# A change to a kernel

A Trainium2 kernel in raw Bass. Each change is traced through the code before it is run; then its result is given, and at the end why.

## The inputs

From the reference program:

~~~python
kernel_name = 'mk_seq_postln_d2_jaxref_r8_1ed09e'
~~~

The reference program's inputs, by name, type and shape:

~~~text
L0_attn_x: float32 [2, 1024, 512]
L0_attn_Win: float32 [64, 512]
L0_attn_bin: float32 [64]
L0_attn_ln1_w: float32 [4, 64]
L0_attn_ln1_b: float32 [4, 64]
L0_attn_phz_re: float32 [4, 64]
L0_attn_phz_im: float32 [4, 64]
L0_attn_lc_re: float32 [4, 64]
L0_attn_lc_im: float32 [4, 64]
L0_attn_sc_lin: float32 [4, 64]
L0_attn_ln2_w: float32 [4, 64]
L0_attn_ln2_b: float32 [4, 64]
L0_attn_W1: float32 [4, 256, 64]
L0_attn_b1: float32 [4, 256]
L0_attn_W2: float32 [4, 64, 256]
L0_attn_b2: float32 [4, 64]
L0_attn_lnl_w: float32 [64]
L0_attn_lnl_b: float32 [64]
L0_attn_Wout: float32 [512, 64]
L0_attn_bout: float32 [512]
L0_ffn_weight: float32 [512, 512]
L0_ffn_lora_A: float32 [8, 512, 16]
L0_ffn_lora_B: float32 [8, 16, 512]
L0_ffn_gw1: float32 [32, 512]
L0_ffn_gb1: float32 [32]
L0_ffn_ln_gamma: float32 [32]
L0_ffn_ln_beta: float32 [32]
L0_ffn_gw2: float32 [8, 32]
L0_ffn_gb2: float32 [8]
L1_attn_w_q: float32 [512, 512]
L1_attn_w_k: float32 [512, 512]
L1_attn_w_v: float32 [512, 512]
L1_attn_w_o: float32 [512, 512]
L1_ffn_gate_w: float32 [2048, 512]
L1_ffn_gate_scale: float32 [2048, 1]
L1_ffn_up_w: float32 [2048, 512]
L1_ffn_up_scale: float32 [2048, 1]
L1_ffn_down_w: float32 [512, 2048]
L1_ffn_down_scale: float32 [512, 1]
~~~

## The kernel

This version passes the check below. Parts that the changes do not touch are left out, as marked.

~~~python
import numpy as np
from contextlib import ExitStack
import concourse.bass as bass
from concourse import mybir
from concourse.alu_op_type import AluOpType as ALU
ACT = mybir.ActivationFunctionType
AX = mybir.AxisListType
F32 = mybir.dt.float32
F32R = mybir.dt.float32r
BF16 = mybir.dt.bfloat16
P = 128
B, L, D = 2, 1024, 512
TOK = B * L
KC = D // P
NT = TOK // P
HALF = L // 2
NL, DH, DFF = 4, 64, 256
FC = DFF // DH
NE, ER = 8, 16
NG = 4 * NE
CAPACITY = int(3.0 * TOK / NE)
NH, DK = 32, 16
GH = 4
NGRP = B * NH // GH
KT = L // P
HID = 2048
HC = HID // P
EPS = 1e-5
THRESH = 0.7
C_ID, C_CEN, C_ONE, C_BLK, C_REV = 0, P, 2 * P, 3 * P, 3 * P + 2
C_END = C_REV + NE
(Q_L1W, Q_L1B, Q_RE, Q_IM, Q_LR, Q_LI, Q_SCL, Q_L2W, Q_L2B, Q_B2, Q_BIN, Q_LNW, Q_LNB) = range(0, 52, 4)
Q_B1 = 52
Q_GS = Q_B1 + NL * FC
Q_US = Q_GS + HC
Q_END = Q_US + HC
R_BOUT, R_DS = 0, D
R_GB1 = 2 * D
R_GAM, R_BET, R_GB2 = R_GB1 + NG, R_GB1 + 2 * NG, R_GB1 + 3 * NG
R_END = R_GB2 + NE
class Chain:
    def __init__(self, engine, sem):
        self.engine, self.sem, self.base, self.n = engine, sem, 0, 0
    def step(self, instruction):
        instruction.then_inc(self.sem, 1)
        self.n += 1
        self.engine.wait_ge(self.sem, self.base + self.n)
def build(nc, x_tok, x_feat, win, w1, w2, wout, main_w, ag_w, lora_b, gw2, wqkv, wo, tern, consts, pcol, prow, out):
    ctx = ExitStack()
    with ctx:
        sem = lambda name: ctx.enter_context(nc.semaphore(name))
        sems = lambda name, n=2: [sem(f"{name}{i}") for i in range(n)]
        def sb(stack, name, shape, dt=F32):
            return stack.enter_context(nc.sbuf_tensor(name, shape, dt))
        psum = ctx.enter_context(nc.psum_tensor("psum", [P, 8, 512], F32))
# ... lines 56 to 121 left out
        tern_sb = sb(cd, "tern_sb", [P, 24, L], F32R)
        at = ExitStack()
        qst = [sb(at, f"qst{i}", [P, GH, L], BF16) for i in range(3)]
        kst = [sb(at, f"kst{i}", [P, GH, L], BF16) for i in range(3)]
        vg = [sb(at, f"vg{i}", [P, KT, GH * 2 * DK]) for i in range(3)]
        o_sb = sb(at, "o_sb", [P, L])
        wraw = sb(at, "wraw", [P, L])
        mx = [sb(at, f"mx{i}", [P, GH, KT, 2]) for i in range(2)]
        nm = sb(at, "nm", [P, GH * KT])
        nmh = sb(at, "nmh", [GH * KT, P], BF16)
        nml = sb(at, "nml", [GH * KT, P], BF16)
        pst = ExitStack()
        probs = [sb(pst, f"probs{i}", [P, L]) for i in range(2 * GH)]
# ... lines 135 to 137 left out
        pst.close()
        at.close()
        x3s = ExitStack()
        x3h = sb(x3s, "x3h", [P, KC, TOK], F32R)
# ... lines 142 to 145 left out
        od = [sb(op, f"od{k}", [P, KC, P]) for k in range(4)]
        x3t = [sb(op, f"x3t{k}", [P, D]) for k in range(8)]
        den_sb = od[0]
        op.close()
        ff = ExitStack()
        hh = [sb(ff, f"hh{k}", [P, HALF], F32R) for k in range(2)]
        hl = [sb(ff, f"hl{k}", [P, HALF], F32R) for k in range(2)]
        sg = [sb(ff, f"sg{k}", [P, HALF]) for k in range(2)]
        hid = [sb(ff, f"hid{k}", [P, HALF]) for k in range(2)]
        yt = sb(ff, "yt", [P, 4, D])
        xin = sb(ff, "xin", [P, 4, D])
        ff.close()
        x3s.close()
        cd.close()
        ps_c = [psum[:, s, :] for s in range(2)]
        ps_b = [psum[:, 2 + s, :] for s in range(2)]
        ps_f = [[psum[:, 4 + 2 * s + k, :] for k in range(2)] for s in range(2)]
        ld_const, ld_x, ld_win, ld_wout = sem("ld_const"), sems("ld_x"), sem("ld_win"), sem("ld_wout")
        ld_xres = sem("ld_xres")
        zeroed, ld_w = sem("zeroed"), sem("ld_w")
        dve_chain, pool_chain, act_chain = sem("dve_chain"), sem("pool_chain"), sem("act_chain")
        mag2_ready, invm_ready, mag_ready, decay_ready = sem("mag2_ready"), sem("invm_ready"), sem("mag_ready"), sem("decay_ready")
        tables_ready = sem("tables_ready")
        inproj = sems("inproj")
        h_ready, centered, squared, hc_copied = sems("h_ready"), sems("centered"), sems("squared"), sems("hc_copied")
        var_sums, var_ready, rstd_ready = sems("var_sums"), sems("var_ready"), sems("rstd_ready")
        spread, z_ready, y_ready, yn_ready = sems("spread"), sems("z_ready"), sems("y_ready"), sems("yn_ready")
        im_in_ready, zi_ready, im_p_ready = sems("im_in_ready"), sems("zi_ready"), sems("im_p_ready")
        up_done, g_ready, down_done = sems("up_done"), sems("g_ready"), sems("down_done")
        ld_bw = sem("ld_bw")
        xres_biased = sem("xres_biased")
        proj_done, var4_ready, rstd4_ready, tile_ready = sem("proj_done"), sem("var4_ready"), sem("rstd4_ready"), sem("tile_ready")
        tr_done, xt_ready, lg_done, lg_ready = sem("tr_done"), sem("xt_ready"), sem("lg_done"), sem("lg_ready")
        gvar_ready, grstd_ready, gh_ready, ght_done, ght_ready = (sem(n) for n in ("gvar_ready", "grstd_ready", "gh_ready", "ght_done", "ght_ready"))
        gates_done, gap_ready, gexp_ready, oh_ready, cnt_done = (sem(n) for n in ("gates_done", "gap_ready", "gexp_ready", "oh_ready", "cnt_done"))
        tmpw_ready, wtr_done, tmpwt_ready = sem("tmpw_ready"), sem("wtr_done"), sem("tmpwt_ready")
        bproj_done, added = sem("bproj_done"), sem("added")
        st_x2 = sem("st_x2")
        ld_qkv, hi_ready, r1_ready, mid_ready, lo_ready, qk_done = (sem(n) for n in ("ld_qkv", "hi_ready", "r1_ready", "mid_ready", "lo_ready", "qk_done"))
        v_done, v_ready, vpad_ready = (sem(n) for n in ("v_done", "v_ready", "vpad_ready"))
        st_parts, st_v, ld_abs = sems("st_parts"), sems("st_v"), sems("ld_abs")
        abs_done, abs_sum, abs_all, thr_ready = (sem(n) for n in ("abs_done", "abs_sum", "abs_all", "thr_ready"))
        ld_stack, ld_v, ld_nm = sems("ld_stack", 3), sems("ld_v", 3), sems("ld_nm", 3)
        ones_ready, mx_done, mx_read, nm_ready, nmt_done, nmt_read = (sem(n) for n in ("ones_ready", "mx_done", "mx_read", "nm_ready", "nmt_done", "nmt_read"))
        nmh_ready = sem("nmh_ready")
        score_done, exp_done, pv_done, o_ready, st_o = (sem(n) for n in ("score_done", "exp_done", "pv_done", "o_ready", "st_o"))
        st_nm = sem("st_nm")
        ld_tern = sem("ld_tern")
        tern_chain = sem("tern_chain")
        qk_dram = nc.dram_tensor("qk_dram", [2, 3, B * D, L], BF16).ap()
        v_dram = nc.dram_tensor("v_dram", [NGRP, L, GH * 2 * DK], F32).ap()
        nm_dram = nc.dram_tensor("nm_dram", [2, GH * KT, P], BF16).ap()
        o_dram = nc.dram_tensor("o_dram", [B * D, L], F32).ap()
        den_dram = nc.dram_tensor("den_dram", [B * NH, L], F32).ap()
        x2_dram = nc.dram_tensor("x2_dram", [TOK, D], F32).ap()
        rec_dram = nc.dram_tensor("rec_dram", [B * NH, L], F32).ap()
        x3_dram = nc.dram_tensor("x3_dram", [TOK, D], F32).ap()
        ld_den, den_ready, st_rec = (sem(n) for n in ("ld_den", "den_ready", "st_rec"))
        ld_rb, normed, oproj_done = sem("ld_rb"), sem("normed"), sem("oproj_done")
        ld_od, ld_x2t, st_x3 = sems("ld_od"), sems("ld_x2t"), sem("st_x3")
        x_added, x_stats, x_mv, x_var, x_rstd, x3_ready = (sem(n) for n in ("x_added", "x_stats", "x_mv", "x_var", "x_rstd", "x3_ready"))
        x3_tr, x3h_ready, x3l_ready = sem("x3_tr"), sem("x3h_ready"), sem("x3l_ready")
        gate_up_done, silu_ready, hid_ready, hh_ready, hl_ready = (sem(n) for n in ("gate_up_done", "silu_ready", "hid_ready", "hh_ready", "hl_ready"))
        ffn_done, yt_ready, ld_xin, st_out = sem("ffn_done"), sem("yt_ready"), sem("ld_xin"), sem("st_out")
        f_added, out_ready = sem("f_added"), sem("out_ready")
        Q_PART, K_PART = (0, 0, 1, 0, 2, 1), (0, 1, 0, 2, 0, 1)
        SR = 6 * DK
        UNITS = [(b, w, c) for b in range(B) for c in range(KC) for w in range(2)]
        NU = len(UNITS)
        first_maxima = [(0, m) for m in range(64)] + ["turn"] + [(1, m) for m in range(32)]
        def first_maxima_after(kind, n):
            if kind == "v":
                at, count = 3 * (n - 2), 3
            else:
                at, count = 3 * (NT - 2) + 4 * (n - 2), 4
            return first_maxima[at:at + count] if at >= 0 else []
        score_bank = lambda c, e: (c + e) % 3
        max_bank = lambda c, m: (3, 6, 7)[(c + m) % 3]
        turn_bank = lambda c: max_bank(c + 1, 2)
        qk_banks = lambda u: slice(0, 2) if u % 2 == 0 else slice(4, 6)
        v_bank = lambda t: (2, 5)[t % 2]
        def over_groups(engine, body):
            body(0, 0)
            with engine.Fori(0, (NGRP - 4) // 3) as i:
                for c in range(1, 4):
                    body(i, c)
            for g in range(NGRP - 3, NGRP):
                body(0, g)
        def at_least(engine, semaphore, i, per, c):
            wait_for(engine, semaphore, i * per + c)
        def wait_for(engine, semaphore, count):
            if not isinstance(count, int) or count > 0:
                engine.wait_ge(semaphore, count)
        def ahead(engine):
            engine.wait_ge(ld_const, 48)
        block = ctx.enter_context(nc.Block())
        @block.sync
        def _(sp):
            sp.dma_start(pc[:, :], pcol).then_inc(ld_const, 16)
            sp.dma_start(cst[:, :], consts).then_inc(ld_const, 16)
            sp.dma_start(pr[:, :], prow).then_inc(ld_const, 16)
            sp.dma_start(win_sb[:, :, :], win.rearrange("(k p) d -> p k d", p=P)).then_inc(ld_win, 16)
            xf = x_feat.rearrange("(k p) t -> p k t", p=P)
            for s in range(2):
                for b in range(B):
                    t0 = b * L + s * HALF
                    sp.dma_start(xt[:, :, t0:t0 + HALF], xf[:, :, t0:t0 + HALF]).then_inc(ld_x[s], 16)
            def load_layer(i):
                for b in range(B):
                    r = slice(DH * b, DH * b + DH)
                    sp.dma_start(w1bd[r, :, r], w1[i].rearrange("d (c f) -> d c f", c=FC)).then_inc(ld_w, 16)
                    sp.dma_start(w2bd[r, :, r], w2[i].rearrange("(c f) d -> f c d", c=FC)).then_inc(ld_w, 16)
            sp.wait_ge(zeroed, 4)
            load_layer(0)
            for b in range(B):
                sp.dma_start(wout_sb[DH * b:DH * b + DH, b, :], wout).then_inc(ld_wout, 16)
            sp.dma_start(xres[:, :, :], x_tok.rearrange("(t p) d -> p t d", p=P)).then_inc(ld_xres, 16)
            sp.dma_start(main_sb[:, :, :], main_w.rearrange("(k p) n -> p k n", p=P)).then_inc(ld_bw, 16)
            sp.dma_start(ag_sb[:, :, :], ag_w.rearrange("(k p) n -> p k n", p=P)).then_inc(ld_bw, 16)
            sp.dma_start(lorab_sb[:, :], lora_b).then_inc(ld_bw, 16)
            for t in range(4):
                sp.dma_start(gw2_sb[NG * t:NG * t + NG, t, :], gw2).then_inc(ld_bw, 16)
            with sp.Fori(1, NL) as i:
                for s in range(2):
                    sp.wait_ge(down_done[s], i)
                for b in range(B):
                    r = slice(DH * b, DH * b + DH)
                    sp.dma_start(w1bd[r, :, r], w1[bass.ds(i, 1)].rearrange("o d (c f) -> (o d) c f", c=FC)).then_inc(ld_w, 16)
                    sp.dma_start(w2bd[r, :, r], w2[bass.ds(i, 1)].rearrange("o (c f) d -> (o f) c d", c=FC)).then_inc(ld_w, 16)
            for s in range(2):
                sp.wait_ge(yn_ready[s], NL + 1)
            sp.dma_start(wqkv_sb[:, :, :], wqkv.rearrange("w (k p) n -> p (w k) n", p=P)).then_inc(ld_qkv, 16)
            for q in range(4):
                sp.wait_ge(tile_ready, NT + 4 * q + 4)
                sp.dma_start(x2_dram.rearrange("(t p) d -> p t d", p=P)[:, 4 * q:4 * q + 4, :], xres[:, 4 * q:4 * q + 4, :]).then_inc(st_x2, 16)
            def load_stack(i, c):
                rows = lambda w, n: qk_dram[w, n].rearrange("(g j d) t -> g d j t", j=GH, d=DK)[i * 3 + c] if isinstance(i, int) else \
                    qk_dram[w, n].rearrange("(g j d) t -> g d j t", j=GH, d=DK)[bass.ds(i * 3 + c, 1)].rearrange("o d j t -> (o d) j t")
                for st, w, order in ((qst, 0, Q_PART), (kst, 1, K_PART)):
                    for m, n in enumerate(order):
                        sp.dma_start(st[c % 3][DK * m:DK * m + DK, :, :], rows(w, n)).then_inc(ld_stack[c % 3], 16)
            def load_v(i, c):
                src = v_dram[bass.ds(i * 3 + c, 1)].rearrange("o (k p) n -> p (o k) n", p=P)
                sp.dma_start(vg[c % 3][:, :, :], src).then_inc(ld_v[c % 3], 16)
            def load_nm(i, c):
                at_least(sp, nmt_read, i, 3, c + 1)
                for r, src in ((0, nmh), (1, nml)):
                    sp.dma_start(nm_dram[r], src[:, :]).then_inc(st_nm, 16)
                at_least(sp, st_nm, i, 3 * 32, 32 * (c + 1))
                sp.dma_start(qst[c % 3][SR:SR + 2, :, :].rearrange("r j t -> r (j t)"), nm_dram.rearrange("r p t -> r (p t)")).then_inc(ld_nm[c % 3], 16)
            def store_parts(u):
                b, w, c = UNITS[u]
                sp.wait_ge(lo_ready, u + 1)
                r0 = b * D + P * c
                sp.dma_start(qk_dram[w, :, r0:r0 + P, :].rearrange("n p t -> p n t"), parts[u % 2][:, :, :]).then_inc(st_parts[u % 2], 16)
            def store_v(t):
                sp.wait_ge(v_ready, t + 1)
                b, t0 = t // KT, t % KT * P
                dst = v_dram[b * NGRP // B:(b + 1) * NGRP // B, t0:t0 + P, :].rearrange("g p n -> p g n")
                sp.dma_start(dst, vpad[t % 2][:, :, :].rearrange("p (g j) e -> p g (j e)", j=GH)).then_inc(st_v[t % 2], 16)
# ... lines 306 to 324 left out
            def store_o(i, c):
                at_least(sp, o_ready, i, 3, c + 1)
                for j in range(GH):
                    r0 = (i * 3 + c) * (GH * DK) + DK * j
                    sp.dma_start(o_dram[bass.ds(r0, DK), :], o_sb[2 * DK * j:2 * DK * j + DK, :]).then_inc(st_o, 16)
                    sp.dma_start(den_dram[bass.ds((i * 3 + c) * GH + j, 1), :], o_sb[2 * DK * j + DK:2 * DK * j + DK + 1, :]).then_inc(st_o, 16)
            def group(i, c):
                last = isinstance(i, int) and 3 * i + c + 2 >= NGRP
                if not last:
                    at_least(sp, score_done, i, 192, 64 * c)
                    load_stack(i, c + 2)
                if not (isinstance(i, int) and 3 * i + c == 0):
                    store_o(i, c - 1)
                if not last:
                    at_least(sp, pv_done, i, 48, 16 * c)
                    load_v(i, c + 2)
                if not (isinstance(i, int) and 3 * i + c + 1 >= NGRP):
                    load_nm(i, c + 1)
# ... lines 343 to 375 left out
            def store_x3(q):
                for k in range(4):
                    t, slot = 4 * q + k, 4 * (q % 2) + k
                    sp.wait_ge(x3_ready, t + 1)
                    sp.dma_start(x3_dram[P * t:P * t + P, :], x3t[slot][:, :]).then_inc(st_x3, 16)
# ... lines 381 to 388 left out
            def write_out(n):
                wait_for(sp, f_added, n * 4)
                sp.dma_start(xin[:, :, :], x3_dram.rearrange("(n k p) d -> p n k d", p=P, k=4)[:, bass.ds(n, 1)].rearrange("p o k d -> p (o k) d")).then_inc(ld_xin, 16)
                for k in range(4):
                    sp.wait_ge(out_ready, n * 4 + k + 1)
                    sp.dma_start(out[bass.ds(n * HALF + k * P, P), :], yt[:, k, :]).then_inc(st_out, 16)
# ... lines 395 to 399 left out
        def _(pool):
# ... lines 401 to 404 left out
            def ln_rstd(n, s):
                pool.wait_ge(var_ready[s], n + 1)
                nc.gpsimd.tensor_tensor(rstd8[s][:, :], var8[s][:, :], mhalf[:, 0:8], ALU.pow).then_inc(rstd_ready[s], 1)
# ... lines 408 to 427 left out
            def rstd_tiles(r):
                for q in range(4):
                    sl = slice(4 * q, 4 * q + 4)
                    pool.wait_ge(var4_ready, 4 * r + q + 1)
                    nc.gpsimd.tensor_tensor(rstd[:, sl], varr[:, sl], mhalf[:, sl], ALU.pow).then_inc(rstd4_ready, 1)
# ... lines 433 to 450 left out
            for c in range(24):
                w = c // 8
                pool.dma_start(wraw[:, :], tern[c]).then_inc(ld_tern, 16)
                pool.wait_ge(ld_tern, 16 * c + 16)
                pch.step(nc.gpsimd.tensor_scalar(tern_sb[:, c, :], wraw[:, :], thr[:, w:w + 1], None, ALU.is_gt))
                pch.step(nc.gpsimd.tensor_scalar(wraw[:, :], wraw[:, :], nthr[:, w:w + 1], None, ALU.is_lt))
                pch.step(nc.gpsimd.tensor_tensor(tern_sb[:, c, :], tern_sb[:, c, :].bitcast(F32), wraw[:, :], ALU.subtract))
            for r, applied in ((0, x3_ready), (4, out_ready)):
# ... lines 459 to 470 left out
            def ln_square(n, s):
                act.wait_ge(centered[s], n + 1)
                nc.scalar.activation(sq[s][:, :], ps_c[s], ACT.Square).then_inc(squared[s], 1)
                nc.scalar.activation(hc[s][:, :], ps_c[s], ACT.Copy).then_inc(hc_copied[s], 1)
# ... lines 475 to 498 left out
            def evac_x(n, t):
                act.wait_ge(tr_done, n + 1)
                nc.scalar.activation(x1t[:, :, P * t:P * t + P], psum[:, 4 + n % 2, :].rearrange("p (k t) -> p k t", k=KC), ACT.Copy).then_inc(xt_ready, 1)
# ... lines 502 to 520 left out
            def abs_chunk(c):
                act.wait_ge(ld_abs[c % 2], 16 * (c // 2) + 16)
                nc.scalar.activation(wabs[:, c % 2, :], wabs[:, c % 2, :], ACT.Abs, accum_out=absum[:, c:c + 1]).then_inc(abs_done, 1)
            def hi_part(u):
                act.wait_ge(qk_done, u + 1)
                if u >= 2:
                    act.wait_ge(st_parts[u % 2], 16 * (u // 2))
                nc.scalar.activation(parts[u % 2][:, 0, :], psum[:, qk_banks(u), :].rearrange("p a t -> p (a t)"), ACT.Copy).then_inc(hi_ready, 1)
            def mid_part(u):
                act.wait_ge(r1_ready, u + 1)
                nc.scalar.activation(parts[u % 2][:, 1, :], resid[u % 2][:, :], ACT.Copy).then_inc(mid_ready, 1)
# ... lines 532 to 548 left out
            def group(i, c):
                first = isinstance(i, int) and 3 * i + c == 0
                for e in range(2 * GH * KT):
                    n, a = e // 2, e % 2
                    at_least(act, score_done, i, 192, 64 * c + e + 1)
                    if e % (2 * GH) == 0:
                        at_least(act, pv_done, i, 48, 16 * c + 2 * (n // GH) - 2)
                    nc.scalar.activation(probs[n % (2 * GH)][:, a * HALF:a * HALF + HALF], psum[:, score_bank(c, e), :], ACT.Exp, scale=DK ** -0.5).then_inc(exp_done, 1)
                    if e == 2 * GH - 1 and not first:
                        copy_o(i, c - 1)
            def copy_o(i, c):
                at_least(act, pv_done, i, 48, 16 * c + 16)
                at_least(act, st_o, i, 3 * 128, 128 * c)
                nc.scalar.activation(o_sb[:, :], psum[:, 4:6, :].rearrange("p a t -> p (a t)"), ACT.Copy).then_inc(o_ready, 1)
# ... lines 563 to 568 left out
            def ffn_block(n):
                for f in range(HC):
                    act.wait_ge(gate_up_done, n * HC + f + 1)
                    wait_for(act, hid_ready, n * HC + f - 1)
                    nc.scalar.activation(sg[f % 2][:, :], psum[:, 4 + 2 * (f % 2), :], ACT.Silu, scale=pc[:, Q_GS + f:Q_GS + f + 1]).then_inc(silu_ready, 1)
                    act.wait_ge(hid_ready, n * HC + f + 1)
                    wait_for(act, ffn_done, n * HC + f - 1)
                    nc.scalar.activation(hh[f % 2][:, :], hid[f % 2][:, :], ACT.Copy).then_inc(hh_ready, 1)
# ... lines 577 to 580 left out
        def _(dve):
# ... lines 582 to 595 left out
            tt(w(0), w(0), w(1), ALU.add)
            ts(w(8), w(0), 1e-30, None, ALU.is_ge, ALU.bypass)
            nc.vector.tensor_scalar(w(2), w(0), 1e-30, None, ALU.max).then_inc(mag2_ready, 1)
            dve.wait_ge(invm_ready, 1)
            nc.vector.tensor_tensor(w(4), w(2), w(3), ALU.mult).then_inc(mag_ready, 1)
# ... lines 601 to 610 left out
            tt(w(0), w(0), w(1), ALU.add)
            ts(w(12), w(0), -1.0, None, ALU.mult, ALU.bypass)
            n = 1
            while n < L:
# ... lines 615 to 623 left out
                if n < L:
# ... lines 625 to 627 left out
                    tt(w(6), w(0), w(1), ALU.subtract)
                    ts(w(7), w(9), 2.0, None, ALU.mult, ALU.bypass)
                    tt(w(0), w(6), w(6), ALU.mult)
                    tt(w(1), w(7), w(7), ALU.mult)
# ... lines 632 to 638 left out
            def ln_var(n, s):
                dve.wait_ge(var_sums[s], n + 1)
                nc.vector.tensor_scalar(var8[s][:, :], ps_b[s][:, 0:8], EPS, None, ALU.add).then_inc(var_ready[s], 1)
            def ln_scale(n, s):
                dve.wait_ge(spread[s], n + 1)
                dve.wait_ge(hc_copied[s], n + 1)
                nc.vector.tensor_tensor(z[s][:, :], ps_b[s], hc[s][:, :], ALU.mult).then_inc(z_ready[s], 1)
            start, PER = ch.n, 8
            with dve.Fori(0, NL) as i:
# ... lines 648 to 653 left out
                for s in range(2):
                    sl = slice(s * HALF, s * HALF + HALF)
                    dve.wait_ge(y_ready[s], i + 1)
                    tt(re_in[s][:, :], cos[:, bass.ds(i, 1), sl].rearrange("p o t -> p (o t)"), y[s][:, :], ALU.mult)
                    first = wcol(11) if s == 0 else zr[0][:, HALF - 1:HALF]
                    ch.step(nc.vector.tensor_tensor_scan(zr[s][:, :], wcol(13).to_broadcast([P, HALF]), re_in[s][:, :], first, ALU.mult, ALU.add))
                    dve.wait_ge(im_in_ready[s], i + 1)
                    first = wcol(12) if s == 0 else zi[0][:, HALF - 1:HALF]
                    nc.vector.tensor_tensor_scan(zi[s][:, :], wcol(13).to_broadcast([P, HALF]), im_in[s][:, :], first, ALU.mult, ALU.add).then_inc(zi_ready[s], 1)
                    tt(re_p[s][:, :], cos[:, bass.ds(i, 1), sl].rearrange("p o t -> p (o t)"), zr[s][:, :], ALU.mult)
# ... lines 664 to 682 left out
            def ln_tiles(r, q, projected):
# ... lines 684 to 690 left out
                for t in range(4 * q, 4 * q + 4):
                    dve.wait_ge(dve_chain, ch.n - 3 if t % 4 == 0 else ch.n - 3)
                    ch.step(nc.vector.bn_aggr(mv[:, t, :], stats[:, t % 4, :]))
                sl = slice(4 * q, 4 * q + 4)
                nc.vector.tensor_scalar(varr[:, sl], mv[:, sl, 1], EPS, None, ALU.add).then_inc(var4_ready, 1)
                dve.wait_ge(rstd4_ready, 4 * r + q + 1)
                for t in range(4 * q, 4 * q + 4):
# ... lines 698 to 703 left out
            G = lambda k: gs[:, k, :]
# ... lines 705 to 707 left out
            red(G(0), gh[:, :, :], ALU.add)
            ts(G(0), G(0), 1.0 / NG, None, ALU.mult, ALU.bypass)
            tt(gh[:, :, :], gh[:, :, :], over(G(0), NG), ALU.subtract)
            tt(gsq[:, :, :], gh[:, :, :], gh[:, :, :], ALU.mult)
# ... lines 712 to 716 left out
            tt(gh[:, :, :], gh[:, :, :], row(R_BET, NG, NT), ALU.add)
            nc.vector.tensor_scalar(gh[:, :, :], gh[:, :, :], 0.0, None, ALU.max).then_inc(gh_ready, 1)
            E_ = lambda k: ge[:, k, :, :]
            revb = rev.unsqueeze(1).to_broadcast([P, NT, NE])
            dve.wait_ge(gates_done, 1)
            tt(E_(0), psum[:, 5, 0:P].rearrange("p (t e) -> p t e", t=NT), row(R_GB2, NE, NT), ALU.add)
            def top(k, gates, best):
                red(best, gates, ALU.max)
                tt(E_(2), gates, over(best, NE), ALU.is_equal)
                tt(E_(2), E_(2), revb, ALU.mult)
                red(G(6), E_(2), ALU.max)
                tt(oh[:, k, :, :], E_(2), over(G(6), NE), ALU.is_equal)
            top(0, E_(0), G(3))
            ts(E_(3), oh[:, 0, :, :], -3e38, None, ALU.mult, ALU.bypass)
            tt(E_(1), E_(0), E_(3), ALU.add)
            top(1, E_(1), G(7))
            nc.vector.tensor_tensor(G(4), G(7), G(3), ALU.subtract).then_inc(gap_ready, 1)
            nc.vector.tensor_copy(E_(4), oh[:, 0, :, :]).then_inc(oh_ready, 1)
            dve.wait_ge(gexp_ready, 1)
            ts(G(8), G(5), 1.0, None, ALU.add, ALU.bypass)
            ch.step(nc.vector.reciprocal(G(8), G(8)))
            tt(G(9), G(5), G(8), ALU.mult)
            dve.wait_ge(cnt_done, 1)
            red(cnt[:, :, :], psum[:, 4, 0:2 * P].rearrange("p (k t e) -> p k e t", k=2, t=NT), ALU.add)
            ts(cnt[:, :, :], cnt[:, :, :], float(CAPACITY), 1.0 / ER, ALU.is_le, ALU.mult)
            for k in range(2):
                tt(E_(k), oh[:, k, :, :], over(G(8 + k), NE), ALU.mult)
                tt(E_(k), E_(k), cnt[:, k, :].unsqueeze(1).to_broadcast([P, NT, NE]), ALU.mult)
            tt(wexp[:, :, :], E_(0), E_(1), ALU.add)
            for q in range(4):
                sl = slice(4 * q, 4 * q + 4)
                nc.vector.tensor_tensor(tmpw[:, sl, :].rearrange("p t (e r) -> p t e r", e=NE), lg[:, sl, 0:P].rearrange("p t (e r) -> p t e r", e=NE),
                                        wexp[:, sl, :].unsqueeze(3).to_broadcast([P, 4, NE, ER]), ALU.mult).then_inc(tmpw_ready, 1)
            for q in range(4):
                ln_tiles(1, q, bproj_done)
            def first_part(u):
                dve.wait_ge(hi_ready, u + 1)
                if u >= 2:
                    dve.wait_ge(lo_ready, u - 1)
                nc.vector.tensor_tensor(resid[u % 2][:, :], psum[:, qk_banks(u), :].rearrange("p a t -> p (a t)"), parts[u % 2][:, 0, :], ALU.subtract).then_inc(r1_ready, 1)
            def last_part(u):
                dve.wait_ge(mid_ready, u + 1)
                nc.vector.tensor_tensor(parts[u % 2][:, 2, :], resid[u % 2][:, :], parts[u % 2][:, 1, :], ALU.subtract).then_inc(lo_ready, 1)
            def maximum(i, c, m):
                qt, j, a = m // (2 * GH), m // 2 % GH, m % 2
                at_least(dve, mx_done, i, 192, 64 * c + m + 1)
                nc.vector.tensor_reduce(mx[c % 2][:, j, qt, a:a + 1], psum[:, max_bank(c, m), :], AX.X, ALU.max).then_inc(mx_read, 2)
            def finish_maxima(i, c):
                at_least(dve, mx_read, i, 2 * 192, 2 * (64 * c + 64))
                at_least(dve, nmt_done, i, 3, c)
                nc.vector.tensor_reduce(nm[:, :].rearrange("p (j q) -> p j q", j=GH), mx[c % 2][:, :, :, :], AX.X, ALU.max, negate=True).then_inc(nm_ready, 1)
                at_least(dve, nmt_done, i, 3, c + 1)
                if not (isinstance(i, int) and 3 * i + c == 0):
                    dve.wait_ge(ld_nm[(c - 1) % 3], ((i + (c - 1) // 3) + 1) * 16)
                ch2.step(nc.vector.tensor_copy(nmh[:, :], psum[0:GH * KT, turn_bank(c), 0:P]))
                nc.vector.tensor_tensor(nml[:, :], psum[0:GH * KT, turn_bank(c), 0:P], nmh[:, :], ALU.subtract).then_inc(nmt_read, 1)
            def first_maxima_of(kind, n):
                for what in first_maxima_after(kind, n):
                    if what == "turn":
                        finish_maxima(0, 0)
                    else:
                        maximum(0, *what)
            ch2 = Chain(dve, nmh_ready)
            dve.wait_ge(tmpwt_ready, 4)
            dve.wait_ge(bproj_done, NT)
            dve.wait_ge(tr_done, 2 * NT)
            dve.wait_ge(st_x2, 64)
            for k in range(2):
                nc.vector.memset(vpad[k][:, :, DK:DK + 1], 1.0).then_inc(vpad_ready, 1)
                nc.vector.memset(vpad[k][:, :, DK + 1:], 0.0).then_inc(vpad_ready, 1)
            for k in range(3):
                nc.vector.memset(kst[k][SR:SR + 2, :, :], 1.0).then_inc(ones_ready, 1)
            for f, u in ((first_part, 0), (first_part, 1), (last_part, 0), (last_part, 1)):
                f(u)
            for t in range(NT):
                first_maxima_of("v", t)
            for u in range(2, NU):
                first_part(u)
                if u >= 3:
                    last_part(u - 1)
                if u == 12:
                    dve.wait_ge(abs_done, 24)
                    nc.vector.tensor_reduce(absum3[:, :], absum[:, :].rearrange("p (w c) -> p w c", w=3), AX.X, ALU.add).then_inc(abs_sum, 1)
                if u == 13:
                    dve.wait_ge(abs_all, 1)
                    ts(thr[:, :], psum[:, 2, 0:3], 1.0 / (D * HID), THRESH, ALU.mult, ALU.mult)
                    nc.vector.tensor_scalar(nthr[:, :], thr[:, :], -1.0, None, ALU.mult).then_inc(thr_ready, 1)
                first_maxima_of("u", u)
            last_part(NU - 1)
            def group(i, c):
                ch2.base, ch2.n = i * 3 + c + 1, 0
                g = 3 * i + c if isinstance(i, int) else 1
                if g + 1 < NGRP:
                    for m in range(32, 64):
                        maximum(i, c + 1, m)
                    finish_maxima(i, c + 1)
                if g + 2 < NGRP:
                    for m in range(32):
                        maximum(i, c + 2, m)
            over_groups(dve, group)
            dve.wait_ge(ld_den, 16)
            nc.vector.reciprocal(den_sb[:, :, :], den_sb[:, :, :]).then_inc(den_ready, 1)
            def normalise(q):
                dve.wait_ge(ld_rb, 64 * q + 64)
                dve.wait_ge(ld_od[q % 2], 64 * (q // 2) + 64)
                for k in range(4):
                    nc.vector.tensor_tensor(od[k][:, :, :], od[k][:, :, :], rb[:, :, P * k:P * k + P], ALU.mult).then_inc(normed, 1)
            def ln_stats(r, q, x, added):
                for k in range(4):
                    dve.wait_ge(added, q * 4 + k + 1)
                    nc.vector.bn_stats(stats[:, k, :], x(k)).then_inc(x_stats, 1)
                dve.wait_ge(x_stats, q * 4 + 4 * r + 4)
                nc.vector.memset(varr[:, 0:4], EPS).then_inc(x_mv, 1)
                for k in range(4):
                    nc.vector.bn_aggr(mv[:, k, :], stats[:, k, :]).then_inc(x_mv, 1)
                dve.wait_ge(x_mv, q * 5 + 5 * r + 5)
                nc.vector.tensor_tensor(varr[:, 0:4], mv[:, 0:4, 1], varr[:, 0:4], ALU.add).then_inc(x_var, 1)
            def ln_apply(r, q, x, ready):
                dve.wait_ge(x_rstd, q + r + 1)
                for k in range(4):
                    nc.vector.tensor_scalar(x(k), x(k), mv[:, k, 0:1], rstd[:, k:k + 1], ALU.subtract, ALU.mult).then_inc(ready, 1)
            normalise(0)
            for q in range(4):
                x = lambda k: x3t[4 * (q % 2) + k][:, :]
                dve.wait_ge(ld_x2t[q % 2], 64 * (q // 2) + 64)
                for k in range(4):
                    dve.wait_ge(oproj_done, 4 * q + k + 1)
                    nc.vector.tensor_tensor(x(k), psum[:, k, :], x(k), ALU.add).then_inc(x_added, 1)
                ln_stats(0, q, x, x_added)
                if q < 3:
                    normalise(q + 1)
                ln_apply(0, q, x, x3_ready)
                for t in range(4 * q, 4 * q + 4):
                    dve.wait_ge(x3h_ready, t + 1)
                    nc.vector.tensor_tensor(x3l[:, :, P * t:P * t + P], psum[:, 4 + t % 4, :].rearrange("p (k t) -> p k t", k=KC), x3h[:, :, P * t:P * t + P].bitcast(F32), ALU.subtract).then_inc(x3l_ready, 1)
            yk = lambda k: yt[:, k, :]
            def hidden(n, f):
                dve.wait_ge(silu_ready, n * HC + f + 1)
                wait_for(dve, hl_ready, n * HC + f - 1)
                nc.vector.scalar_tensor_tensor(hid[f % 2][:, :], psum[:, 5 + 2 * (f % 2), :], pc[:, Q_US + f:Q_US + f + 1], sg[f % 2][:, :], ALU.mult, ALU.mult).then_inc(hid_ready, 1)
                dve.wait_ge(hh_ready, n * HC + f + 1)
                wait_for(dve, ffn_done, n * HC + f - 1)
                nc.vector.tensor_tensor(hl[f % 2][:, :], hid[f % 2][:, :], hh[f % 2][:, :].bitcast(F32), ALU.subtract).then_inc(hl_ready, 1)
            def finish(n):
                dve.wait_ge(ld_xin, n * 16 + 16)
                for k in range(4):
                    dve.wait_ge(yt_ready, n * 4 + k + 1)
                    nc.vector.tensor_tensor(yk(k), yk(k), xin[:, k, :], ALU.add).then_inc(f_added, 1)
                ln_stats(4, n, yk, f_added)
                ln_apply(4, n, yk, out_ready)
            def block_of_tokens(n, first):
                for f in range(HC):
                    hidden(n, f)
                    if f == 0 and not first:
                        finish(n - 1)
                dve.wait_ge(ffn_done, n * HC + HC)
                wait_for(dve, st_out, n * 64)
                for k in range(4):
                    nc.vector.tensor_tensor(yk(k), psum[:, k, :], pr[:, R_DS:R_DS + D], ALU.mult).then_inc(yt_ready, 1)
            dve.wait_ge(x3_tr, NT)
            dve.wait_ge(x3l_ready, NT)
            dve.wait_ge(st_x3, 16 * NT)
            block_of_tokens(0, True)
# ... lines 880 to 883 left out
        def _(pe):
# ... lines 885 to 894 left out
            def ln_center(n, s):
                pe.wait_ge(h_ready[s], n + 1)
                mm(ps_c[s], center, h[:, s, :], start=True, stop=True).then_inc(centered[s], 1)
            def ln_sums(n, s):
                pe.wait_ge(squared[s], n + 1)
                for t in range(4):
                    last = mm(ps_b[s][:, 2 * t:2 * t + 2], sq[s][:, P * t:P * t + P], blk_mean, start=True, stop=True)
                last.then_inc(var_sums[s], 1)
            def ln_spread(n, s):
                pe.wait_ge(rstd_ready[s], n + 1)
                for t in range(4):
                    for b in range(B):
                        last = mm(ps_b[s][DH * b:DH * b + DH, P * t:P * t + P], rstd8[s][:, 2 * t + b:2 * t + b + 1].to_broadcast([P, DH]), ident, start=True, stop=True)
                last.then_inc(spread[s], 1)
# ... lines 909 to 930 left out
            def out_proj(q):
                for t in range(4 * q, 4 * q + 4):
                    b, s = t // (NT // B), (t // 4) % 2
                    if t < 4:
                        pe.wait_ge(yn_ready[0], NL + 1)
                        pe.wait_ge(yn_ready[1], NL + 1)
                        pe.wait_ge(ld_wout, 32)
                    else:
                        pe.wait_ge(added, t - 3)
                    mm(psum[:, t % 4, :], y[s][:, P * (t % 4):P * (t % 4) + P], wout_sb[:, b, :], start=True, stop=True).then_inc(proj_done, 1)
            def transpose_x(n, t):
                pe.wait_ge(tile_ready, n + 1)
                if n >= 2:
                    pe.wait_ge(xt_ready, n - 1)
                if n == NT:
                    pe.wait_ge(ght_ready, 1)
                for k in range(KC):
                    last = nc.tensor.transpose(psum[:, 4 + n % 2, P * k:P * k + P], xres[:, t, P * k:P * k + P], ident)
                last.then_inc(tr_done, 1)
            def lora_gate(t):
                pe.wait_ge(xt_ready, t + 1)
                if t >= 2:
                    pe.wait_ge(lg_ready, t - 1)
                for k in range(KC):
                    last = mm(psum[:, 6 + t % 2, 0:P + NG], x1t[:, k, P * t:P * t + P], ag_sb[:, k, :], start=(k == 0), stop=(k == KC - 1))
                last.then_inc(lg_done, 1)
            def main_proj(q):
                for t in range(4 * q, 4 * q + 4):
                    pe.wait_ge(added, NT + t - 3)
                    for k in range(KC):
                        mm(psum[:, t % 4, :], x1t[:, k, P * t:P * t + P], main_sb[:, k, :], start=(k == 0), stop=False)
            out_proj(0)
            pe.wait_ge(ld_bw, 16 * 7)
            for q in range(4):
                if q < 3:
                    out_proj(q + 1)
                for t in range(4 * q, 4 * q + 4):
                    transpose_x(t, t)
                    if t >= 1:
                        lora_gate(t - 1)
            lora_gate(NT - 1)
            main_proj(0)
            pe.wait_ge(gh_ready, 1)
            for q in range(4):
                last = nc.tensor.transpose(psum[:, 4, P * q:P * q + P], gh[:, 4 * q:4 * q + 4, :].rearrange("p t n -> p (t n)"), ident)
            last.then_inc(ght_done, 1)
            pe.wait_ge(ght_ready, 1)
            for q in range(4):
                last = mm(psum[:, 5, 4 * NE * q:4 * NE * q + 4 * NE], ght[:, q, :], gw2_sb[:, :, :].rearrange("p t e -> p (t e)"), start=True, stop=True)
            last.then_inc(gates_done, 1)
            pe.wait_ge(oh_ready, 1)
            mm(psum[:, 4, 0:2 * P], ones, oh[:, :, :, :].rearrange("p k t e -> p (k t e)"), start=True, stop=True).then_inc(cnt_done, 1)
            for q in range(4):
                if q >= 1:
                    main_proj(q)
                pe.wait_ge(tmpw_ready, q + 1)
                if q == 0:
                    pe.wait_ge(lg_ready, NT)
                if q >= 2:
                    pe.wait_ge(tmpwt_ready, q - 1)
                for t in range(4):
                    last = nc.tensor.transpose(psum[:, 6 + q % 2, P * t:P * t + P], tmpw[:, 4 * q + t, :], ident)
                last.then_inc(wtr_done, 1)
                pe.wait_ge(tmpwt_ready, q + 1)
                for t in range(4 * q, 4 * q + 4):
                    mm(psum[:, t % 4, :], tmpwt[:, t, :], lorab_sb[:, :], start=False, stop=True).then_inc(bproj_done, 1)
                if q >= 1:
                    for t in range(4 * q - 4, 4 * q):
                        transpose_x(NT + t, t)
            for t in range(NT - 4, NT):
                transpose_x(NT + t, t)
            def maximum(i, c, m):
                qt, j, a = m // (2 * GH), m // 2 % GH, m % 2
                if m == 0:
                    pe.wait_ge(ld_stack[c % 3], ((i + c // 3) + 1) * 192)
                if m == 2:
                    at_least(pe, nmt_read, i, 3, c)
                at_least(pe, mx_read, i, 2 * 192, 2 * (64 * c + m - 2))
                mm(psum[:, max_bank(c, m), :], qst[c % 3][0:SR, j, P * qt:P * qt + P], kst[c % 3][0:SR, j, a * HALF:a * HALF + HALF], start=True, stop=True).then_inc(mx_done, 1)
            def turn_maxima(i, c):
                at_least(pe, nm_ready, i, 3, c + 1)
                nc.tensor.transpose(psum[0:GH * KT, turn_bank(c), 0:P], nm[:, :], ident).then_inc(nmt_done, 1)
            def first_maxima_of(kind, n):
                for what in first_maxima_after(kind, n):
                    if what == "turn":
                        turn_maxima(0, 0)
                    else:
                        maximum(0, *what)
            def project_unit(u):
                b, w, c = UNITS[u]
                if u >= 2:
                    pe.wait_ge(r1_ready, u - 1)
                if u == 3:
                    pe.wait_ge(v_ready, NT)
                for a in range(2):
                    for k in range(KC):
                        last = mm(psum[:, qk_banks(u), :][:, a, :], wqkv_sb[:, w * KC + k, P * c:P * c + P], x1t[:, k, b * L + a * HALF:b * L + a * HALF + HALF], start=(k == 0), stop=(k == KC - 1))
                last.then_inc(qk_done, 1)
            def project_v(t):
                if t == 1:
                    pe.wait_ge(r1_ready, 2)
                if t >= 2:
                    pe.wait_ge(v_ready, t - 1)
                for k in range(KC):
                    last = mm(psum[:, v_bank(t), :], x1t[:, k, P * t:P * t + P], wqkv_sb[:, 2 * KC + k, :], start=(k == 0), stop=(k == KC - 1))
                last.then_inc(v_done, 1)
            pe.wait_ge(ld_qkv, 16)
            pe.wait_ge(xt_ready, 2 * NT)
            pe.wait_ge(added, 2 * NT)
            for u in range(2):
                project_unit(u)
            for t in range(NT):
                project_v(t)
                first_maxima_of("v", t)
            for u in range(2, NU):
                if u == 13:
                    pe.wait_ge(abs_sum, 1)
                    mm(psum[:, 2, 0:3], ones, absum3[:, :], start=True, stop=True).then_inc(abs_all, 1)
                project_unit(u)
                first_maxima_of("u", u)
            pe.wait_ge(ones_ready, 3)
            pe.wait_ge(thr_ready, 1)
            def scores(i, c, e):
                n, a = e // 2, e % 2
                kt, j = n // GH, n % GH
                at_least(pe, exp_done, i, 192, 64 * c + e - 2)
                mm(psum[:, score_bank(c, e), :], kst[c % 3][0:SR + 2, j, P * kt:P * kt + P], qst[c % 3][0:SR + 2, j, a * HALF:a * HALF + HALF], start=True, stop=True).then_inc(score_done, 1)
            def gather(i, c, kt, a):
                at_least(pe, exp_done, i, 192, 64 * c + 2 * GH * kt + 2 * GH)
                if kt == 0 and a == 0:
                    at_least(pe, o_ready, i, 3, c)
                    pe.wait_ge(ld_v[c % 3], ((i + c // 3) + 1) * 16)
                for j in range(GH):
                    r = slice(2 * DK * j, 2 * DK * j + 2 * DK)
                    last = mm(psum[r, 4 + a, :], vg[c % 3][:, kt, r], probs[(GH * kt + j) % (2 * GH)][:, a * HALF:a * HALF + HALF], start=(kt == 0), stop=(kt == KT - 1))
                last.then_inc(pv_done, 1)
            def group(i, c):
                g = 3 * i + c if isinstance(i, int) else 1
                if g == 0:
                    pe.wait_ge(r1_ready, NU)
                pe.wait_ge(ld_nm[c % 3], ((i + c // 3) + 1) * 16)
                for h in range(2 * KT):
                    kt, a = h // 2, h % 2
                    ahead_by = 1 if h < KT else 2
                    for k in range(4):
                        if g + ahead_by < NGRP:
                            maximum(i, c + ahead_by, 4 * ((h + KT) % (2 * KT)) + k)
                        scores(i, c, 4 * h + k)
                        if h == KT and k == 0 and g + 1 < NGRP:
                            turn_maxima(i, c + 1)
                    if kt > 0:
                        gather(i, c, kt - 1, a)
                    elif g > 0:
                        gather(i, c - 1, KT - 1, a)
            over_groups(pe, group)
            for a in range(2):
                gather(0, NGRP - 1, KT - 1, a)
            def out_projection(q):
                if q == 0:
                    pe.wait_ge(ld_qkv, 32)
                    pe.wait_ge(o_ready, NGRP)
                for k in range(4):
                    pe.wait_ge(normed, 4 * q + k + 1)
                    if q > 0:
                        pe.wait_ge(x_added, 4 * q - 4 + k + 1)
                    for c in range(KC):
                        last = mm(psum[:, k, :], od[k][:, c, :], wo_sb[:, c, :], start=(c == 0), stop=(c == KC - 1))
                    last.then_inc(oproj_done, 1)
            out_projection(0)
            for q in range(4):
                if q < 3:
                    out_projection(q + 1)
                for k in range(4):
                    t = 4 * q + k
                    pe.wait_ge(x3_ready, t + 1)
                    if q > 0:
                        pe.wait_ge(x3l_ready, t - 3)
                    for c in range(KC):
                        last = nc.tensor.transpose(psum[:, 4 + k, P * c:P * c + P], x3t[4 * (q % 2) + k][:, P * c:P * c + P], ident)
                    last.then_inc(x3_tr, 1)
            def gate_up(n, f):
                wait_for(pe, hid_ready, n * HC + f - 1)
                cols = slice(P * (f % 8), P * (f % 8) + P)
                for w in range(2):
                    for k in range(KC):
                        for x in (x3h, x3l):
                            last = mm(psum[:, 4 + 2 * (f % 2) + w, :], tern_sb[:, 8 * w + 2 * k + f // 8, cols], x[:, k, bass.ds(n * HALF, HALF)],
                                      start=(k == 0 and x is x3h), stop=(k == KC - 1 and x is x3l))
                last.then_inc(gate_up_done, 1)
            def down(n, f):
                pe.wait_ge(hl_ready, n * HC + f + 1)
                if f == 0:
                    wait_for(pe, yt_ready, n * 4)
                cols = slice(D * (f % 2), D * (f % 2) + D)
                for k in range(4):
                    for x in (hh, hl):
                        last = mm(psum[:, k, :], x[f % 2][:, P * k:P * k + P], tern_sb[:, 16 + f // 2, cols], start=(f == 0 and x is hh), stop=(f == HC - 1 and x is hl))
                last.then_inc(ffn_done, 1)
# ... lines 1129 to 1132 left out
            def ffn_block(n, last):
                for f in range(HC):
                    down(n, f)
                    if f + 2 < HC:
                        gate_up(n, f + 2)
                    elif not last:
                        gate_up(n + 1, f + 2 - HC)
# ... lines 1140 to 1143 left out
def kernel(**inputs):
# ... lines 1145 to 1162 left out
    columns = [both(attn(n)).T for n in ("ln1_w", "ln1_b", "phz_re", "phz_im", "lc_re", "lc_im", "sc_lin", "ln2_w", "ln2_b", "b2")]
    columns += [np.broadcast_to(both(attn(n))[:, None], (P, 4)) for n in ("bin", "lnl_w", "lnl_b")]
    columns += [both(attn("b1").reshape(NL, FC, DH)).reshape(NL * FC, P).T]
    columns += [tf(n).reshape(HC, P).T for n in ("gate_scale", "up_scale")]
# ... lines 1167 to 1187 left out
    args = [nc.dram_tensor(name, value.shape, mybir.dt.from_np(value.dtype), kind="ExternalInput").ap() for name, value in arrays.items()]
    out = nc.dram_tensor("out", [TOK, D], F32, kind="ExternalOutput").ap()
    build(nc, *args, out)
    result = run_bass_kernel_spmd(nc, [arrays], core_ids=[0])
    return result.results[0]["out"].reshape(B, L, D)
~~~

## The check

Each version is built for the chip and then run in the instruction-level simulator with its race detector on. The run must end, and the outputs must be finite and agree with the reference within bounds. A version can fail by a data race, a semaphore race, a deadlock, NaN or inf, wrong values, a read of memory that it has not written, or a refusal by the build. The simulator fills memory that was never written with NaN and refuses most reads of bytes that still belong to an earlier tile.

## Change 1, to the kernel above

~~~diff
--- before.py
+++ after.py
@@ -218,7 +218,7 @@
                 at, count = 3 * (n - 2), 3
             else:
                 at, count = 3 * (NT - 2) + 4 * (n - 2), 4
-            return first_maxima[at:at + count] if at >= 0 else []
+            return first_maxima[at:at + count] if n >= 2 else []
         score_bank = lambda c, e: (c + e) % 3
         max_bank = lambda c, m: (3, 6, 7)[(c + m) % 3]
         turn_bank = lambda c: max_bank(c + 1, 2)
@@ -791,6 +791,7 @@
             for t in range(NT):
                 first_maxima_of("v", t)
             for u in range(2, NU):
+                first_maxima_of("u", u)
                 first_part(u)
                 if u >= 3:
                     last_part(u - 1)
@@ -801,7 +802,6 @@
                     dve.wait_ge(abs_all, 1)
                     ts(thr[:, :], psum[:, 2, 0:3], 1.0 / (D * HID), THRESH, ALU.mult, ALU.mult)
                     nc.vector.tensor_scalar(nthr[:, :], thr[:, :], -1.0, None, ALU.mult).then_inc(thr_ready, 1)
-                first_maxima_of("u", u)
             last_part(NU - 1)
             def group(i, c):
                 ch2.base, ch2.n = i * 3 + c + 1, 0
@@ -1010,8 +1010,8 @@
             def turn_maxima(i, c):
                 at_least(pe, nm_ready, i, 3, c + 1)
                 nc.tensor.transpose(psum[0:GH * KT, turn_bank(c), 0:P], nm[:, :], ident).then_inc(nmt_done, 1)
-            def first_maxima_of(kind, n):
-                for what in first_maxima_after(kind, n):
+            def first_maxima_of(kind, n, start=0, end=None):
+                for what in first_maxima_after(kind, n)[start:end]:
                     if what == "turn":
                         turn_maxima(0, 0)
                     else:
@@ -1023,6 +1023,7 @@
                 if u == 3:
                     pe.wait_ge(v_ready, NT)
                 for a in range(2):
+                    first_maxima_of("u", u, 2 * a, 2 * a + 2)
                     for k in range(KC):
                         last = mm(psum[:, qk_banks(u), :][:, a, :], wqkv_sb[:, w * KC + k, P * c:P * c + P], x1t[:, k, b * L + a * HALF:b * L + a * HALF + HALF], start=(k == 0), stop=(k == KC - 1))
                 last.then_inc(qk_done, 1)
@@ -1047,7 +1048,6 @@
                     pe.wait_ge(abs_sum, 1)
                     mm(psum[:, 2, 0:3], ones, absum3[:, :], start=True, stop=True).then_inc(abs_all, 1)
                 project_unit(u)
-                first_maxima_of("u", u)
             pe.wait_ge(ones_ready, 3)
             pe.wait_ge(thr_ready, 1)
             def scores(i, c, e):
~~~

### Trace

1. The hunks in order.
   - The guard in `first_maxima_after` changes from `at >= 0` to `n >= 2`.
   - DVE loop: `first_maxima_of("u", u)` goes from the end of iteration u to its front, ahead of `first_part(u)`, `last_part(u-1)` and the abs steps. It touches PSUM banks 3, 6, 7, `mx`, `nm`, `nmh`, `nml`, `mx_read`, `nm_ready`, `nmt_read`.
   - PE `first_maxima_of` gains a slice `[start:end]`.
   - PE `project_unit` issues two entries before each half `a`.
   - The PE call after `project_unit(u)` goes.

2. Guard. For "v", `at = 3*(n-2)`, so `n >= 2` and `at >= 0` agree. For "u", `at = 42 + 4*(n-2)`: n=0 gives 34 and n=1 gives 38, both non-negative. `project_unit(0)` and `(1)` now call the list, and the new guard returns `[]` for both, so nothing is issued twice.

3. Do PE and DVE still issue the same list? It has 64+1+32 = 97 entries. "v" covers 0..41. u=2 covers 42..45, u=7 covers 62..65, u=15 covers 94..96. Slices [0:2] and [2:4] cover four; at u=15 the second half gets one. u=7 on PE is (0,62), (0,63), half 0, turn, (1,0), half 1. Order within the list is the same on both engines.

4. Banks. `qk_banks` gives 0-1 or 4-5; `max_bank` gives 3, 6, 7; `turn_bank(0)` = `max_bank(1,2)` = 3. Could a maximum's `start=True` clear a projection's partial sum? The Trainium skill's PSUM page has a first matmul clear bits over its own 2 KiB bank only. The maxima sit between halves, never inside a k loop, and in other banks. Closed.

5. Reuse of banks 3, 6, 7. The PE waits `mx_read` at `2*(64c+m-2)`. (0,45) waits 86, meaning 43 reads, 0..42; m=42 used the same bank. (1,0) in bank 6 waits 124, so m=61 is read. (1,1) in bank 7 waits 126. The turn follows `nm_ready`, after `mx_read` 128, so m=63 in bank 3 is read. (1,2) returns to bank 3 and waits `nmt_read` 1, which follows the `nml` read.

6. Can PE and DVE wait on each other? u=2: PE needs `r1_ready` 1, already given, then issues (0,42), (0,43), half 0, (0,44), (0,45). (0,45) needs the read of (0,42); DVE now does that before `first_part(2)`, which needs `qk_done` 3 through `hi_ready`. Had DVE kept the old place, `first_part(2)` would wait on a unit whose maxima wait on DVE; the DVE hunk is the matching half. Closed for u=2.

7. u=7: DVE reads (0,62), (0,63), then `finish_maxima(0,0)` raises `nm_ready` and waits `nmt_done` 1. PE, past half 0, waits `nm_ready` 1 and transposes. DVE reached this after `first_part(6)` and `last_part(5)`, which need only unit 6. At u=8, (1,2) needs `nmt_read`, given in DVE iteration 7. No cycle.

8. u=12/13: `abs_sum` is raised in DVE iteration 12 after maxima(12) and `first_part(12)`, all served by `project_unit(12)`. PE at 13 takes `abs_sum`, writes bank 2, then unit 13; DVE reads (0-based) maxima of 13, `first_part(13)`, then waits `abs_all`. Bank 2's last V read is covered by `v_ready` NT at u=3. Order holds.

9. ACT and SP: `hi_part(u)` waits the store of u-2, which follows `last_part(u-2)`, in DVE iteration u-1 (before the loop for u=2, 3). That still precedes maxima(u), so no new wait reaches forward.

10. (1,0) waits `ld_stack[1]` 192, now before half 1 of unit 7 instead of after it. Group 1 needs rows 64..127, which are in units 0 and 1, stored early. Only an SP order with that load behind `store_parts(6)` would cycle, since `last_part(6)` follows unit 7. That SP order is in the left-out lines 306 to 324; nothing printed puts the load so late.

11. Tail. u=15 ends maxima at (1,31); DVE's group then takes (1,32). PE group 0 waits `r1_ready` NU before scores reuse banks 0-1, and `thr_ready` covers bank 2. `resid` and `parts` keep their `lo_ready` and `st_parts` waits. `first_part`/`last_part` share no buffer with the maxima.

12. Weighing. No printed line shows a fault. The riskiest new access is the turn and (1,0) inside unit 7; `nm_ready` is met because DVE runs its maxima ahead of `first_part(7)`. The residual doubt is the unseen place of the group 1 stack load. The forecast is a pass.

Verdict before the run: it passes the check (chance of passing: 88 in 100).

### Result

The version passed the check.

## Why change 1 passed

A near version deadlocked:

~~~text
DeadlockException: Deadlock detected!
simulate(): machine quiescent with 48 timeline(s) still parked — deadlock:
  core 0 I-104: parked on SemWait { wait: SyncWait { sync_type: semaphore, id: 182, ant_name: Some("lo_ready"), wait_mode: sem_ge_imm, wait_value: Some(1), wait_reg: None }, receive_overhead_ns: 0 }
  core 0 I-1414: parked on SemWait { wait: SyncWait { sync_type: semaphore, id: 183, ant_name: Some("qk_done"), wait_mode: sem_ge_imm, wait_value: Some(1), wait_reg: None }, receive_overhead_ns: 8 }
[cut]
~~~

From that version to this one:

~~~diff
--- before.py
+++ after.py
@@ -219,5 +219,5 @@
             else:
                 at, count = 3 * (NT - 2) + 4 * (n - 2), 4
-            return first_maxima[at:at + count] if at >= 0 else []
+            return first_maxima[at:at + count] if n >= 2 else []
         score_bank = lambda c, e: (c + e) % 3
         max_bank = lambda c, m: (3, 6, 7)[(c + m) % 3]
~~~

The easiest place to break is the first two units. The change puts `first_maxima_of("u", u, 2 * a, 2 * a + 2)` inside `project_unit`, which the PE also calls for u = 0 and 1. For kind "u", `at = 3 * (NT - 2) + 4 * (n - 2)` gives 34 and 38 there, so the guard `at >= 0` would let entries through. `if n >= 2 else []` returns nothing.

The near version has only the old guard. Its PE would begin unit 0 with `maximum(0, 0, 34)`, which waits for `mx_read` 2 * 32 = 64. DVE raises `mx_read` only after `first_part(0)`, which needs `hi_ready`, which needs `qk_done` 1 from that same unit. The message shows the wait for `qk_done` 1, which matches `hi_part(0)`, and one for `lo_ready` 1, which matches `store_parts(0)`. The PE's own wait is cut from the message, so `mx_read` is the likely one. In the earlier passing kernel the old guard was harmless: "u" lists were requested only from `for u in range(2, NU)`.

From u = 2 on, DVE runs `first_maxima_of("u", u)` before `first_part(u)`. Thus (0,45), which needs 43 reads (`mx_read` 86), gets the read of (0,42) without waiting for unit 2. This rule comes from the code's waits; the message shows only the stall at unit 0.

On a chip. No chip run of this version is shown, and a pass in the simulator leaves that open.

The trace in hindsight. Step 2 decided the first units, and steps 6 and 7 the later ones. Step 2 is right but stops at "nothing is issued twice"; the worse consequence of the old guard is a deadlock before unit 0 ends, which the trace does not name. Recounted: 97 entries, u = 7 takes 62 to 65, u = 15 takes 94 to 96, and (1,0) waits for 124. Step 10 rested on left-out SP lines; the pass settles in the simulator that the group 1 stack load does not sit behind `store_parts(6)`. Step 8 also leaves the ACT order of the abs chunks unseen, and the run ended without a stall there.

To carry over. When a call moves into a function that earlier iterations also use, evaluate its index guard for those iterations, and check that each wait it adds is met by work the other engine issues before it needs that function's result.
